# A change to a kernel

A Trainium2 kernel in Tile for eight cores. Each change is traced through the code before it is run; then its result is given, and at the end why.

## The inputs

From the reference program:

~~~python
kernel_name = 'mk_sandwich_d1_jaxref_r8_b0f2b5'
~~~

The reference program's inputs, by name, type and shape, before any split over the cores:

~~~text
L0_attn_x: bfloat16 [8, 256, 256]
L0_attn_Wq: bfloat16 [256, 256]
L0_attn_Wk: bfloat16 [256, 64]
L0_attn_Wv: bfloat16 [256, 64]
L0_attn_Wo: bfloat16 [256, 256]
L0_attn_b_out: bfloat16 [256]
L0_ffn_w_router: bfloat16 [8, 256]
L0_ffn_wg: bfloat16 [8, 640, 256]
L0_ffn_wu: bfloat16 [8, 640, 256]
L0_ffn_wd: bfloat16 [8, 256, 640]
L0_ffn_sg: bfloat16 [2, 640, 256]
L0_ffn_su: bfloat16 [2, 640, 256]
L0_ffn_sd: bfloat16 [2, 256, 640]
~~~

## The kernel

This version passes the check below.

~~~python
import numpy as np
import concourse.bass as bass
from concourse import mybir
F32 = mybir.dt.float32
BF = mybir.dt.bfloat16
H16 = mybir.dt.float16
ACT = mybir.ActivationFunctionType
ALU = mybir.AluOpType
AX = mybir.AxisListType
T, D, NH, NG, HD = 256, 256, 32, 8, 8
E, I = 8, 640
PMAX = 60000.0
FALLBACK = True
SCALE = 1.0 / np.sqrt(8.0)
NEG = -1.0e30
def input_shard_spec():
    return {"L0_attn_x": (("core_a", "core_b", "hbm"), None, None)}
def _consts():
    h = np.zeros((128, 1664), np.float32)
    h[:, 0:128] = np.eye(128)
    inv = 1.0 / 10000.0 ** (np.arange(0, HD, 2, dtype=np.float32) / HD)
    fr = np.outer(np.arange(T, dtype=np.float32), inv)
    p = np.arange(128)
    h[:, 128:128 + T] = np.cos(fr).T[p % 4]
    h[:, 128 + T:128 + 2 * T] = np.sin(fr).T[p % 4] * np.where(p % 8 < 4, -1.0, 1.0)[:, None]
    for k in range(4):
        h[:, 640 + 128 * k:768 + 128 * k] = ((p % 32) // 8 == k)[:, None]
        h[:, 1152 + 128 * k:1280 + 128 * k] = (p // 32 == k)[:, None]
    sel = np.zeros((128, 4, 128), np.float32)
    for j in range(4):
        for g in range(4):
            for d in range(8):
                sel[32 * g + 8 * j + d, j, 32 * g + d] = 1.0
    f = np.zeros((128, 142), np.float32)
    f[:, 0:128] = np.eye(128)
    for k in range(4):
        f[:, 128 + k] = (p % 32) // 8 == k
    f[:, 132] = p % 32 != 8
    f[:, 133] = -1.0 * (p % 32 == 8)
    for k in range(4):
        f[:, 134 + k] = p // 32 == k
    for tb in range(2):
        f[:, 138 + tb] = (p + 128 * tb) * 2.0 ** -7 + 2.0 ** -14
    b = np.zeros((128, 256), np.float32)
    b[:, 0:128] = np.where(p[None, :] > p[:, None], NEG, 0.0)
    b[:, 128:] = np.eye(128)
    return h, sel.reshape(128, 512), f, b
def kernel(tc, ins, outs):
    nc = tc.nc
    x_d = ins["L0_attn_x"]
    h_np, sel_np, f_np, b_np = _consts()
    import ml_dtypes
    ch_d = nc.inline_tensor(h_np.astype(np.float16), name="ch16")
    cs_d = nc.inline_tensor(sel_np.astype(np.float16), name="csel")
    cf_d = nc.inline_tensor(f_np, name="cf32")
    cb_d = nc.inline_tensor(b_np.astype(ml_dtypes.bfloat16), name="cbf")
    SYNC = mybir.DependencyInfo(mybir.DependencyClass.Sync, mybir.DependencyReason.DATA)
    with tc.sbuf_pool(name="w", bufs=1) as wp, tc.sbuf_pool(name="wk", bufs=3) as wk, \
            tc.psum_pool(name="ps", bufs=3) as ps:
        BUFS = {"s2": 3, "ms": 1, "pv": 1}
        def P(shape, dt, tag):
            return ps.tile(shape, dt, tag=tag, name=tag, bufs=BUFS[tag])
        def S2():
            return P([128, 2, 512], F32, "s2")
        MANUAL = {mybir.EngineType.PE, mybir.EngineType.Activation, mybir.EngineType.DVE, mybir.EngineType.Pool}
        msched = tc.manual_schedule(engines=MANUAL)
        msched.__enter__()
        wz = wp.tile([128, 512], H16, name="wz")
        nc.vector.memset(wz[:], 0.0)
        wbank = P([128, 512], F32, "pv")
        def warm(n):
            for _ in range(n):
                nc.tensor.matmul(wbank[:], lhsT=wz[:, 0:128], rhs=wz[:], start=True, stop=True, skip_group_check=True)
        x_sb = wp.tile([128, 2, D], BF, name="x_sb")
        wq = wp.tile([128, 2, 256], BF, name="wq")
        wkk = wp.tile([128, 2, 64], BF, name="wkk")
        wv = wp.tile([128, 2, 64], BF, name="wv")
        ch = wp.tile([128, 640], H16, name="ch")
        cm = wp.tile([128, 2, 4, 128], H16, name="cm")
        cf = wp.tile([128, f_np.shape[1]], F32, name="cf")
        cb = wp.tile([128, 256], BF, name="cb")
        cs = wp.tile([128, 4, 128], H16, name="cs")
        wo = wp.tile([128, 2, 256], BF, name="wo")
        bo = wp.tile([1, 256], BF, name="bo")
        wr = wp.tile([8, 256], BF, name="wr")
        nc.sync.dma_start(out=x_sb[:, 0, :], in_=x_d[0, 0:128])
        nc.scalar.dma_start(out=wkk[:], in_=ins["L0_attn_Wk"].rearrange("(k p) c -> p k c", p=128))
        nc.sync.dma_start(out=wq[:], in_=ins["L0_attn_Wq"].rearrange("(k p) c -> p k c", p=128))
        nc.scalar.dma_start(out=ch[:], in_=ch_d[:, 0:640])
        nc.sync.dma_start(out=x_sb[:, 1, :], in_=x_d[0, 128:256])
        nc.scalar.dma_start(out=cm[:].rearrange("p a j t -> p (a j t)"), in_=ch_d[:, 640:1664])
        nc.sync.dma_start(out=wv[:], in_=ins["L0_attn_Wv"].rearrange("(k p) c -> p k c", p=128))
        def late_loads():
            nc.gpsimd.dma_start(out=wo[:], in_=ins["L0_attn_Wo"].rearrange("(k p) c -> p k c", p=128))
            nc.gpsimd.dma_start(out=bo[:], in_=ins["L0_attn_b_out"].rearrange("(o c) -> o c", o=1))
            nc.gpsimd.dma_start(out=cf[:], in_=cf_d[:, :])
            nc.gpsimd.dma_start(out=cb[:], in_=cb_d[:, :])
            nc.gpsimd.dma_start(out=wr[:], in_=ins["L0_ffn_w_router"][:, :])
            nc.gpsimd.dma_start(out=cs[:].rearrange("p j m -> p (j m)"), in_=cs_d[:, :])
        identh = ch[:, 0:128]
        cosT = ch[:, 128:128 + T]
        sinT = ch[:, 128 + T:128 + 2 * T]
        ident32 = cf[:, 0:128]
        lo = cf[:, 138:140]
        maskb = cb[:, 0:128]
        identb = cb[:, 128:256]
        nc.scalar.preload_act_table(ACT.Exp)
        nhalf = wp.tile([128, 2], F32, name="nhalf")
        nc.gpsimd.memset(nhalf[:], -0.5)
        econ = wp.tile([128, 8], F32, name="econ")
        nc.gpsimd.memset(econ[:], float(np.exp(1.0)))
        va = wp.tile([128, 2, NG, 9], H16, name="va")
        nc.gpsimd.memset(va[:, :, :, 8:9], 1.0)
        ones = wp.tile([1, 128], BF, name="ones")
        nc.gpsimd.memset(ones[:], 1.0)
        onec = wp.tile([128, 1], BF, name="onec")
        nc.gpsimd.memset(onec[:], 1.0)
        rank = wp.tile([128, 8], F32, name="rank")
        for e in range(8):
            nc.gpsimd.memset(rank[:, e:e + 1], float(8 - e))
        warm(9)
        def ln_stats(src, name):
            mv = wk.tile([128, 2], F32, name=name + "mv")
            ve = wk.tile([128, 1], F32, name=name + "ve")
            rs = wk.tile([128, 1], F32, name=name + "rs")
            st = wk.tile([128, 6], F32, name=name + "st")
            first = nc.vector.bn_stats(out=st[:], in_=src)
            nc.vector.bn_aggr(out=mv[:], in_=st[:])
            nc.vector.tensor_scalar_add(out=ve[:], in0=mv[:, 1:2], scalar1=1e-5)
            nc.gpsimd.tensor_tensor(out=rs[:], in0=ve[:], in1=nhalf[:, 0:1], op=ALU.pow)
            return mv, rs, first
        wqk = wp.tile([128, 2, 2, 2, 256], BF, name="wqk")
        xnT = wp.tile([128, 2, T], H16, name="xnT")
        v1 = wq[:].rearrange("p k (h d) -> p k h d", d=8)
        kv = wkk[:].rearrange("p k (g d) -> p k g d", d=8)
        v2 = wqk[:, :, 1, 0, :].rearrange("p k (h d) -> p k h d", d=8)
        def ln1_apply(b, mv, rs):
            xn = wk.tile([128, D], H16, name="xn")
            nc.vector.tensor_scalar(out=xn[:], in0=x_sb[:, b, :], scalar1=mv[:, 0:1], scalar2=rs[:],
                                    op0=ALU.subtract, op1=ALU.mult)
            return xn
        def ln1_transpose(b, xn):
            tp = P([128, 2, 128], H16, "ms")
            for k in range(2):
                nc.tensor.transpose(tp[:, k, :], xn[:, 128 * k:128 * k + 128], identh)
            nc.scalar.copy(out=xnT[:, :, 128 * b:128 * b + 128], in_=tp[:])
        mv0, rs0, gate = ln_stats(x_sb[:, 0, :], "l1")
        for k in range(2):
            wka = wqk[:, k, 0, 1, :].rearrange("p (g j d) -> p g j d", g=8, j=4)
            wkr = wqk[:, k, 1, 1, :].rearrange("p (g j d) -> p g j d", g=8, j=4)
            nc.vector.tensor_copy(out=wka, in_=kv[:, k].unsqueeze(2).broadcast_to([128, 8, 4, 8]))
            nc.gpsimd.tensor_copy(out=wkr[:, :, :, 0:4], in_=kv[:, k, :, 4:8].unsqueeze(2).broadcast_to([128, 8, 4, 4]))
            nc.gpsimd.tensor_copy(out=wkr[:, :, :, 4:8], in_=kv[:, k, :, 0:4].unsqueeze(2).broadcast_to([128, 8, 4, 4]))
        nc.scalar.copy(out=v2[:, :, :, 0:4], in_=v1[:, :, :, 4:8])
        nc.scalar.copy(out=v2[:, :, :, 4:8], in_=v1[:, :, :, 0:4])
        xn0 = ln1_apply(0, mv0, rs0)
        ln1_transpose(0, xn0)
        warm(2)
        mv1, rs1, _ = ln_stats(x_sb[:, 1, :], "l1")
        xn1 = ln1_apply(1, mv1, rs1)
        late_loads()
        def tload(shape, name, src):
            t_ = wp.tile(shape, BF, name=name)
            i_ = nc.sync.dma_start_transpose(out=t_[:], in_=src)
            tc.add_manual_dep(i_.ins, gate.ins.name, SYNC, reason="weights after the first loads")
            return t_
        ffw = []
        for nm, e2 in [("s", 0)] + [("w", e) for e in range(4)]:
            g = tload([128, 2, 2 * I], f"{nm}g{e2}", ins[f"L0_ffn_{nm}g"][2 * e2:2 * e2 + 2].rearrange("e i h -> (e i) h"))
            u = tload([128, 2, 2 * I], f"{nm}u{e2}", ins[f"L0_ffn_{nm}u"][2 * e2:2 * e2 + 2].rearrange("e i h -> (e i) h"))
            d = tload([128, 5, 2 * D], f"{nm}d{e2}", ins[f"L0_ffn_{nm}d"][2 * e2:2 * e2 + 2].rearrange("e h i -> (e h) i"))
            ffw += [(g, u, d, 0), (g, u, d, 1)]
        qk = wp.tile([128, 2, 2, T], H16, name="qk")
        qbd = wp.tile([128, 2, 4, T], H16, name="qbd")
        kg = wp.tile([128, 2, 4, T], H16, name="kg")
        def project_pe(b):
            tsl = slice(128 * b, 128 * b + 128)
            pr = S2()
            prv = pr[:].rearrange("p a (q c t) -> p a q c t", q=2, c=2)
            for ar in (1, 0):
                for q in range(2):
                    for c in range(2):
                        for k in range(2):
                            w_ = wq[:, k, 128 * c:128 * c + 128] if (ar, q) == (0, 0) else wqk[:, k, ar, q, 128 * c:128 * c + 128]
                            nc.tensor.matmul(prv[:, ar, q, c, :], lhsT=w_, rhs=xnT[:, k, tsl], start=(k == 0), stop=(k == 1))
            return pr
        def rotary(b, pr):
            tsl = slice(128 * b, 128 * b + 128)
            r16 = wk.tile([128, 4, 128], H16, name="r16")
            nc.scalar.copy(out=r16[:], in_=pr[:, 1, :].rearrange("p (a t) -> p a t", a=4))
            t1 = wk.tile([128, 4, 128], H16, name="t1")
            nc.vector.tensor_tensor(out=t1[:], in0=pr[:, 0, :].rearrange("p (a t) -> p a t", a=4),
                                    in1=cosT[:, tsl].unsqueeze(1).broadcast_to([128, 4, 128]), op=ALU.mult)
            t2 = wk.tile([128, 4, 128], H16, name="t2")
            nc.vector.tensor_tensor(out=t2[:], in0=r16[:], in1=sinT[:, tsl].unsqueeze(1).broadcast_to([128, 4, 128]), op=ALU.mult)
            nc.vector.tensor_tensor(out=qk[:, :, :, tsl].rearrange("p q c t -> p (q c) t"), in0=t1[:], in1=t2[:], op=ALU.add)
            for hf in range(2):
                nc.vector.tensor_tensor(out=kg[:, hf, :, tsl], in0=qk[:, 1, hf, tsl].unsqueeze(1).broadcast_to([128, 4, 128]),
                                        in1=cm[:, 1], op=ALU.mult)
                nc.vector.tensor_tensor(out=qbd[:, hf, :, tsl], in0=qk[:, 0, hf, tsl].unsqueeze(1).broadcast_to([128, 4, 128]),
                                        in1=cm[:, 0], op=ALU.mult)
        def project_v(b):
            tsl = slice(128 * b, 128 * b + 128)
            v = P([128, 64], F32, "ms")
            for k in range(2):
                nc.tensor.matmul(v[:], lhsT=xnT[:, k, tsl], rhs=wv[:, k, :], start=(k == 0), stop=(k == 1))
            nc.scalar.copy(out=va[:, b, :, 0:8], in_=v[:].rearrange("p (g d) -> p g d", d=8))
        pr0 = project_pe(0)
        rotary(0, pr0)
        ln1_transpose(1, xn1)
        pr1 = project_pe(1)
        rotary(1, pr1)
        project_v(0)
        project_v(1)
        ctxT = wp.tile([128, 2, T], H16, name="ctxT")
        x1 = wp.tile([128, 2, D], F32, name="x1")
        xfT = wp.tile([128, 2, T], F32, name="xfT")
        xbT = wp.tile([128, 2, T], BF, name="xbT")
        every = wp.tile([128, 2, 8, D], BF, name="every")
        okt = wp.tile([128, 2, NH], BF, name="okt")
        comb = wp.tile([128, 2, 8], F32, name="comb")
        wrT = wp.tile([128, 2, 8], F32, name="wrT")
        acc = wp.tile([128, 2, D], F32, name="acc")
        res = wp.tile([128, 2, D], BF, name="res")
        jobs = [[(0, u // 4, u % 4, 0), (0, (u + 1) // 4, (u + 1) % 4, 0)] for u in range(0, 8, 2)]
        jobs += [[(1, u // 4, u % 4, 0), (1, u // 4, u % 4, 1)] for u in range(8)]
        pts, pvt = {}, {}
        def S(i):
            st = S2()
            for z, (tb, hf, gg, sb) in enumerate(jobs[i]):
                nc.tensor.matmul(st[:, z, :], lhsT=kg[:, hf, gg, 128 * sb:128 * sb + 128],
                                 rhs=qbd[:, hf, :, 128 * tb:128 * tb + 128], start=True, stop=True, skip_group_check=True)
            pt = wk.tile([128, 2, 512], H16, name="pt", bufs=6)
            nc.scalar.activation(out=pt[:], in_=st[:], func=ACT.Exp, scale=float(SCALE))
            z0 = 0 if tb == 0 else 1
            sel = pt[:, z0:2, :].rearrange("p z (j t) -> p (z j) t", j=4)
            nc.gpsimd.affine_select(out=sel, in_=sel, pattern=[[0, 4 * (2 - z0)], [1, 128]], compare_op=ALU.is_ge,
                                    fill=0.0, base=0, channel_multiplier=-1)
            pts[i] = pt
        def V(i):
            pt = pts[i]
            for z, (tb, hf, gg, sb) in enumerate(jobs[i]):
                if sb != tb:
                    continue
                if tb not in pvt:
                    pvt[tb] = P([128, NH, 9], F32, "pv")
                for j in range(4):
                    for s2 in range(tb + 1):
                        nc.tensor.matmul(pvt[tb][:, 16 * hf + 4 * gg + j, :], lhsT=pt[:, s2 if tb else z, 128 * j:128 * j + 128],
                                         rhs=va[:, s2, 4 * hf + gg, :], start=(s2 == 0), stop=(s2 == tb))
        def check(tb, pv):
            hi = wk.tile([128, NH], F32, name="hi")
            nc.vector.tensor_scalar(out=hi[:], in0=pv[:, :, 8], scalar1=PMAX, scalar2=None, op0=ALU.is_le)
            nc.vector.scalar_tensor_tensor(out=okt[:, tb, :], in0=pv[:, :, 8], scalar=lo[:, tb:tb + 1], in1=hi[:],
                                           op0=ALU.is_ge, op1=ALU.mult)
        def post(tb, pv):
            tsl = slice(128 * tb, 128 * tb + 128)
            rc = wk.tile([128, NH], F32, name="rc")
            nc.vector.reciprocal(out=rc[:], in_=pv[:, :, 8])
            ctx = wk.tile([128, NH, 8], H16, name="ctx")
            nc.vector.tensor_tensor(out=ctx[:], in0=pv[:, :, 0:8], in1=rc[:].unsqueeze(2).broadcast_to([128, NH, 8]), op=ALU.mult)
            check(tb, pv)
            yield
            cp = P([128, 2, 128], H16, "ms")
            for k in range(2):
                nc.tensor.transpose(cp[:, k, :], ctx[:].rearrange("p h d -> p (h d)")[:, 128 * k:128 * k + 128], identh)
            nc.vector.tensor_copy(out=ctxT[:, :, tsl], in_=cp[:])
            yield
            ao = P([128, D], F32, "ms")
            nc.tensor.matmul(ao[:], lhsT=ones[:], rhs=bo[:], start=True, stop=False)
            for k in range(2):
                nc.tensor.matmul(ao[:], lhsT=ctxT[:, k, tsl], rhs=wo[:, k, :], start=False, stop=(k == 1))
            mv, rs, _ = ln_stats(ao[:], "l2")
            yield
            an = wk.tile([128, D], F32, name="an")
            nc.vector.tensor_scalar(out=an[:], in0=ao[:], scalar1=mv[:, 0:1], scalar2=rs[:], op0=ALU.subtract, op1=ALU.mult)
            nc.vector.tensor_tensor(out=x1[:, tb, :], in0=an[:], in1=x_sb[:, tb, :], op=ALU.add)
            mv, rs, _ = ln_stats(x1[:, tb, :], "l3")
            yield
            xnf = wk.tile([128, D], F32, name="xnf")
            nc.vector.tensor_scalar(out=xnf[:], in0=x1[:, tb, :], scalar1=mv[:, 0:1], scalar2=rs[:],
                                    op0=ALU.subtract, op1=ALU.mult)
            yield
            xp = P([128, 2, 128], F32, "ms")
            for k in range(2):
                nc.tensor.transpose(xp[:, k, :], xnf[:, 128 * k:128 * k + 128], ident32)
            nc.vector.tensor_copy(out=xbT[:, :, tsl], in_=xp[:])
            nc.vector.tensor_copy(out=xfT[:, :, tsl], in_=xp[:])
            yield
            lg = P([128, 8], F32, "ms")
            for k in range(2):
                nc.tensor.matmul(lg[:], lhsT=xfT[:, k, tsl], rhs=wrT[:, k, :], start=(k == 0), stop=(k == 1))
            nl = wk.tile([128, 8], F32, name="nl")
            nc.vector.tensor_scalar_mul(out=nl[:], in0=lg[:], scalar1=-1.0)
            sc = wk.tile([128, 8], F32, name="sc")
            nc.gpsimd.tensor_tensor(out=sc[:], in0=econ[:], in1=nl[:], op=ALU.pow)
            yield
            nc.vector.tensor_scalar_add(out=sc[:], in0=sc[:], scalar1=1.0)
            nc.vector.reciprocal(out=sc[:], in_=sc[:])
            cur = sc
            sels = []
            for r in range(2):
                mx = wk.tile([128, 1], F32, name="mx")
                nc.vector.reduce_max(out=mx[:], in_=cur[:], axis=AX.X)
                eq = wk.tile([128, 8], F32, name="eq")
                nc.vector.scalar_tensor_tensor(out=eq[:], in0=cur[:], scalar=mx[:], in1=rank[:], op0=ALU.is_equal, op1=ALU.mult)
                k1 = wk.tile([128, 1], F32, name="k1")
                nc.vector.reduce_max(out=k1[:], in_=eq[:], axis=AX.X)
                oh = wk.tile([128, 8], F32, name="oh")
                nc.vector.tensor_scalar(out=oh[:], in0=eq[:], scalar1=k1[:], scalar2=None, op0=ALU.is_equal)
                sels.append((mx, oh))
                if r == 0:
                    cur = wk.tile([128, 8], F32, name="cur2")
                    nc.vector.scalar_tensor_tensor(out=cur[:], in0=oh[:], scalar=-4.0, in1=sc[:], op0=ALU.mult, op1=ALU.add)
                yield
            tot = wk.tile([128, 1], F32, name="tot")
            nc.vector.tensor_tensor(out=tot[:], in0=sels[0][0][:], in1=sels[1][0][:], op=ALU.add)
            nc.vector.reciprocal(out=tot[:], in_=tot[:])
            sel = wk.tile([128, 8], F32, name="sel")
            nc.vector.tensor_tensor(out=sel[:], in0=sels[0][1][:], in1=sels[1][1][:], op=ALU.add)
            nc.vector.scalar_tensor_tensor(out=comb[:, tb, :], in0=sel[:], scalar=tot[:], in1=sc[:], op0=ALU.mult, op1=ALU.mult)
            yield
        def step(g, n=1):
            for _ in range(n):
                next(g, None)
        def ffn(order, after):
            act = {}
            chunks = [(tb, 2 * p + q, c) for p, tb in order for q in range(2) for c in range(5)]
            pend = []
            seen = []
            def down(tb, n):
                if n == 0:
                    return
                ns = (0, 1) if n == 1 else (n,)
                y = P([128, D], F32, "ms" if len(seen) > 11 and len(seen) % 2 else "pv")
                seen.append(n)
                for m in ns:
                    _, _, dT, q = ffw[m]
                    for c in range(5):
                        nc.tensor.matmul(y[:], lhsT=act[tb, m, c], rhs=dT[:, c, D * q:D * q + D],
                                         start=(m == ns[0] and c == 0), stop=(m == n and c == 4))
                if n == 1:
                    nc.vector.tensor_copy(out=acc[:, tb, :], in_=y[:])
                else:
                    nc.vector.scalar_tensor_tensor(out=acc[:, tb, :], in0=y[:], scalar=comb[:, tb, n - 2:n - 1],
                                                   in1=acc[:, tb, :], op0=ALU.mult, op1=ALU.add)
                if (tb, n) in after:
                    after[tb, n]()
            for i in range(0, len(chunks), 4):
                gu = S2()
                grp = chunks[i:i + 4]
                for z, (tb, n, c) in enumerate(grp):
                    gT, uT, _, q = ffw[n]
                    for a, w in ((0, gT), (1, uT)):
                        for k in range(2):
                            nc.tensor.matmul(gu[:, a, 128 * z:128 * z + 128], lhsT=w[:, k, I * q + 128 * c:I * q + 128 * c + 128],
                                             rhs=xbT[:, k, 128 * tb:128 * tb + 128], start=(k == 0), stop=(k == 1))
                m = 128 * len(grp)
                s_ = wk.tile([128, 512], BF, name="silu")
                nc.scalar.activation(out=s_[:, 0:m], in_=gu[:, 0, 0:m], func=ACT.Silu)
                a_ = wk.tile([128, 512], BF, name="act", bufs=10)
                nc.vector.tensor_tensor(out=a_[:, 0:m], in0=s_[:, 0:m], in1=gu[:, 1, 0:m], op=ALU.mult)
                for z, key in enumerate(grp):
                    act[key] = a_[:, 128 * z:128 * z + 128]
                if pend:
                    down(*pend.pop(0))
                for tb, n, c in grp:
                    if c == 4:
                        pend.append((tb, n))
                yield
            for key in pend:
                down(*key)
        def final(tb):
            mv, rs, _ = ln_stats(acc[:, tb, :], "l4")
            fn = wk.tile([128, D], F32, name="fn")
            nc.vector.tensor_scalar(out=fn[:], in0=acc[:, tb, :], scalar1=mv[:, 0:1], scalar2=rs[:], op0=ALU.subtract, op1=ALU.mult)
            nc.vector.tensor_tensor(out=res[:, tb, :], in0=fn[:], in1=x1[:, tb, :], op=ALU.add)
            cc.remote_dma_broadcast_einops(every[:, tb], res[:, tb, :], remote_sem=cc.sems[tb], repeat="R p f -> S p R f")
            cc.wait_inc(cc.sems[tb], 16, acquire=[every[:, tb]])
            nc.sync.dma_start(out=outs[0].rearrange("r (b p) d -> b p r d", p=128)[tb], in_=every[:, tb])
        for i in range(4):
            S(i)
        wrp = P([128, 2, 8], BF, "ms")
        for k in range(2):
            nc.tensor.transpose(wrp[:, k, :], wr[:, 128 * k:128 * k + 128], identb[0:8, 0:8])
        nc.vector.tensor_copy(out=wrT[:], in_=wrp[:])
        V(0)
        S(4)
        V(1)
        S(5)
        V(2)
        S(6)
        V(3)
        p0 = post(0, pvt[0])
        step(p0)
        S(7)
        step(p0)
        V(4)
        S(8)
        step(p0)
        V(5)
        S(9)
        V(6)
        step(p0)
        S(10)
        V(7)
        S(11)
        V(8)
        V(9)
        step(p0)
        V(10)
        step(p0)
        V(11)
        check(1, pvt[1])
        okp = P([1, 2 * NH], F32, "ms")
        nc.tensor.matmul(okp[:], lhsT=onec[:], rhs=okt[:].rearrange("p a b -> p (a b)"), start=True, stop=True)
        oks = wp.tile([1, 1], F32, name="oks")
        nc.vector.reduce_sum(out=oks[:], in_=okp[:], axis=AX.X)
        bad = wp.tile([1, 1], mybir.dt.int32, name="bad")
        nc.vector.tensor_scalar(out=bad[:], in0=oks[:], scalar1=-1.0, scalar2=float(2 * NH * 128), op0=ALU.mult, op1=ALU.add)
        msched.__exit__(None, None, None)
        def safe_attention(tb, kaug, pv):
            tsl = slice(128 * tb, 128 * tb + 128)
            nj = 4 if tb == 0 else 2
            for hf in range(2):
                mt = wp.tile([128, 4, 128], BF, name=f"m{tb}{hf}")
                nc.gpsimd.memset(mt[:], 0.0)
                for gg in range(4):
                    rows = slice(32 * gg, 32 * gg + 32)
                    for j0 in range(0, 4, nj):
                        s_ = S2()[:, 0, :].rearrange("p (j s) -> p j s", j=nj)
                        nc.tensor.matmul(s_[:, :, 128 * tb:128 * tb + 128], lhsT=identb,
                                         rhs=maskb.unsqueeze(1).broadcast_to([128, nj, 128]),
                                         start=True, stop=True, skip_group_check=True)
                        for jj in range(nj):
                            nc.tensor.matmul(s_[:, jj, :], lhsT=qbd[rows, hf, j0 + jj, tsl], rhs=qk[rows, 1, hf, 0:512 // nj],
                                             start=False, stop=True, skip_group_check=True)
                        nc.vector.reduce_max(out=mt[:, j0:j0 + nj, 32 * gg + 8], in_=s_, axis=AX.X)
                rp = P([128, 4, 128], F32, "ms")
                for j in range(4):
                    nc.tensor.matmul(rp[:, j, :], lhsT=cs[:, j, :], rhs=qk[:, 0, hf, tsl], start=True, stop=False)
                    nc.tensor.matmul(rp[:, j, :], lhsT=mt[:, j, :], rhs=identb, start=False, stop=True)
                qa = wk.tile([128, 4, 128], H16, name="qa")
                nc.scalar.copy(out=qa[:], in_=rp[:])
                for gg in range(4):
                    rows = slice(32 * gg, 32 * gg + 32)
                    pts = []
                    for sb in range(tb + 1):
                        st = S2()
                        nc.tensor.matmul(st[:, 0, :], lhsT=kaug[rows, hf, 128 * sb:128 * sb + 128], rhs=qa[rows],
                                         start=True, stop=True)
                        pt = wk.tile([128, 4, 128], H16, name="spt", bufs=6)
                        nc.scalar.activation(out=pt[:], in_=st[:, 0, :].rearrange("p (j t) -> p j t", j=4), func=ACT.Exp, scale=float(SCALE))
                        if sb == tb:
                            nc.gpsimd.affine_select(out=pt[:], in_=pt[:], pattern=[[0, 4], [1, 128]], compare_op=ALU.is_ge,
                                                    fill=0.0, base=0, channel_multiplier=-1)
                        pts.append(pt)
                    for j in range(4):
                        h = 16 * hf + 4 * gg + j
                        for sb in range(tb + 1):
                            nc.tensor.matmul(pv[:, h, :], lhsT=pts[sb][:, j, :], rhs=va[:, sb, 4 * hf + gg, :],
                                             start=(sb == 0), stop=(sb == tb))
        if FALLBACK:
            unsafe = nc.values_load(bad[0:1, 0:1], min_val=0, max_val=2 * NH * 128)
            with tc.If(unsafe > 0, preferred_fallthrough_block=False, name="unsafe"):
                kaug = wp.tile([128, 2, T], H16, name="kaug")
                nc.vector.tensor_scalar(out=kaug[:], in0=qk[:, 1], scalar1=cf[:, 132:133], scalar2=cf[:, 133:134],
                                        op0=ALU.mult, op1=ALU.add)
                safe_attention(0, kaug, pvt[1])
                step(post(0, pvt[1]), 6)
                safe_attention(1, kaug, pvt[1])
        with tc.manual_schedule(engines=MANUAL):
            ORDER = [(0, 0), (1, 0), (2, 0), (0, 1), (1, 1), (2, 1), (3, 0), (4, 0), (3, 1), (4, 1)]
            AFTER = {(0, 9): lambda: final(0), (1, 9): lambda: final(1)}
            f = ffn(ORDER, AFTER)
            p1 = post(1, pvt[1])
            step(p1)
            step(f)
            step(p0)
            for i in range(14):
                step(p1)
                step(f)
                step(p0)
            coll = tc.collective(replica_groups=[list(range(8))], shared_outs=[every[:]], sems=2)
            cc = coll.__enter__()
            for _ in f:
                pass
            coll.__exit__(None, None, None)
~~~

## The check

Each version is built for the chip and then run in the instruction-level simulator with its race detector on. The run must end, and the outputs must be finite and agree with the reference within bounds. A version can fail by a data race, a semaphore race, a deadlock, NaN or inf, wrong values, a read of memory that it has not written, or a refusal by the build. The simulator fills memory that was never written with NaN and refuses most reads of bytes that still belong to an earlier tile. Tile gives a tile its slot at its first write; tiles of one tag take their slots in the order in which the code first writes them, while other ready work may be reordered; a deadlock over slots is found when the kernel is built.

## Change 1, to the kernel above

~~~diff
--- before.py
+++ after.py
@@ -65,6 +65,7 @@
         MANUAL = {mybir.EngineType.PE, mybir.EngineType.Activation, mybir.EngineType.DVE, mybir.EngineType.Pool}
         msched = tc.manual_schedule(engines=MANUAL)
         msched.__enter__()
+        res = wp.tile([128, 2, D + 2], BF, name="res")
         wz = wp.tile([128, 512], H16, name="wz")
         nc.vector.memset(wz[:], 0.0)
         wbank = P([128, 512], F32, "pv")
@@ -114,6 +115,7 @@
         ones = wp.tile([1, 128], BF, name="ones")
         nc.gpsimd.memset(ones[:], 1.0)
         onec = wp.tile([128, 1], BF, name="onec")
+        nc.gpsimd.memset(res[:, 0, D:D + 2], 0.0)
         nc.gpsimd.memset(onec[:], 1.0)
         rank = wp.tile([128, 8], F32, name="rank")
         for e in range(8):
@@ -216,12 +218,11 @@
         x1 = wp.tile([128, 2, D], F32, name="x1")
         xfT = wp.tile([128, 2, T], F32, name="xfT")
         xbT = wp.tile([128, 2, T], BF, name="xbT")
-        every = wp.tile([128, 2, 8, D], BF, name="every")
+        every = wp.tile([128, 2, 8, D + 2], BF, name="every")
         okt = wp.tile([128, 2, NH], BF, name="okt")
         comb = wp.tile([128, 2, 8], F32, name="comb")
         wrT = wp.tile([128, 2, 8], F32, name="wrT")
         acc = wp.tile([128, 2, D], F32, name="acc")
-        res = wp.tile([128, 2, D], BF, name="res")
         jobs = [[(0, u // 4, u % 4, 0), (0, (u + 1) // 4, (u + 1) % 4, 0)] for u in range(0, 8, 2)]
         jobs += [[(1, u // 4, u % 4, 0), (1, u // 4, u % 4, 1)] for u in range(8)]
         pts, pvt = {}, {}
@@ -323,7 +324,8 @@
         def step(g, n=1):
             for _ in range(n):
                 next(g, None)
-        def ffn(order, after):
+        ORDER = [(0, 0), (1, 0), (2, 0), (0, 1), (1, 1), (2, 1), (3, 0), (4, 0), (3, 1), (4, 1)]
+        def ffn(order):
             act = {}
             chunks = [(tb, 2 * p + q, c) for p, tb in order for q in range(2) for c in range(5)]
             pend = []
@@ -344,8 +346,8 @@
                 else:
                     nc.vector.scalar_tensor_tensor(out=acc[:, tb, :], in0=y[:], scalar=comb[:, tb, n - 2:n - 1],
                                                    in1=acc[:, tb, :], op0=ALU.mult, op1=ALU.add)
-                if (tb, n) in after:
-                    after[tb, n]()
+                if n == 9:
+                    final[0](tb)
             for i in range(0, len(chunks), 4):
                 gu = S2()
                 grp = chunks[i:i + 4]
@@ -370,55 +372,76 @@
                 yield
             for key in pend:
                 down(*key)
-        def final(tb):
-            mv, rs, _ = ln_stats(acc[:, tb, :], "l4")
-            fn = wk.tile([128, D], F32, name="fn")
-            nc.vector.tensor_scalar(out=fn[:], in0=acc[:, tb, :], scalar1=mv[:, 0:1], scalar2=rs[:], op0=ALU.subtract, op1=ALU.mult)
-            nc.vector.tensor_tensor(out=res[:, tb, :], in0=fn[:], in1=x1[:, tb, :], op=ALU.add)
-            cc.remote_dma_broadcast_einops(every[:, tb], res[:, tb, :], remote_sem=cc.sems[tb], repeat="R p f -> S p R f")
-            cc.wait_inc(cc.sems[tb], 16, acquire=[every[:, tb]])
-            nc.sync.dma_start(out=outs[0].rearrange("r (b p) d -> b p r d", p=128)[tb], in_=every[:, tb])
+        final = [None]
+        def exchange(every, res, f):
+            with tc.collective(replica_groups=[list(range(8))], shared_outs=[every[:]], sems=2) as cc:
+                def fin(tb):
+                    mv, rs, _ = ln_stats(acc[:, tb, :], "l4")
+                    fn = wk.tile([128, D], F32, name="fn")
+                    nc.vector.tensor_scalar(out=fn[:], in0=acc[:, tb, :], scalar1=mv[:, 0:1], scalar2=rs[:],
+                                            op0=ALU.subtract, op1=ALU.mult)
+                    nc.vector.tensor_tensor(out=res[:, tb, 0:D], in0=fn[:], in1=x1[:, tb, :], op=ALU.add)
+                    cc.remote_dma_broadcast_einops(every[:, tb], res[:, tb, :], remote_sem=cc.sems[tb], repeat="R p f -> S p R f")
+                    cc.wait_inc(cc.sems[tb], 16, acquire=[every[:, tb]])
+                    nc.sync.dma_start(out=outs[0].rearrange("r (b p) d -> b p r d", p=128)[tb], in_=every[:, tb, :, 0:D])
+                final[0] = fin
+                for _ in f:
+                    pass
         for i in range(4):
             S(i)
         wrp = P([128, 2, 8], BF, "ms")
         for k in range(2):
             nc.tensor.transpose(wrp[:, k, :], wr[:, 128 * k:128 * k + 128], identb[0:8, 0:8])
         nc.vector.tensor_copy(out=wrT[:], in_=wrp[:])
+        S(4)
         V(0)
-        S(4)
+        S(5)
         V(1)
-        S(5)
+        S(6)
         V(2)
-        S(6)
+        S(7)
         V(3)
         p0 = post(0, pvt[0])
         step(p0)
-        S(7)
+        S(8)
         step(p0)
         V(4)
-        S(8)
+        S(9)
         step(p0)
         V(5)
-        S(9)
+        S(10)
         V(6)
         step(p0)
-        S(10)
+        S(11)
         V(7)
-        S(11)
+        step(p0)
         V(8)
         V(9)
-        step(p0)
         V(10)
         step(p0)
+        f = ffn(ORDER)
+        step(f)
         V(11)
-        check(1, pvt[1])
-        okp = P([1, 2 * NH], F32, "ms")
-        nc.tensor.matmul(okp[:], lhsT=onec[:], rhs=okt[:].rearrange("p a b -> p (a b)"), start=True, stop=True)
-        oks = wp.tile([1, 1], F32, name="oks")
-        nc.vector.reduce_sum(out=oks[:], in_=okp[:], axis=AX.X)
+        p1 = post(1, pvt[1])
+        step(p1)
+        step(f)
+        step(p0, 2)
+        for i in range(14):
+            step(p1)
+            step(f)
+            step(p0, 2)
+        okf = wp.tile([128, 1], F32, name="okf")
+        nc.vector.reduce_sum(out=okf[:], in_=okt[:].rearrange("p a b -> p (a b)"), axis=AX.X)
+        nc.vector.tensor_scalar(out=res[:, 1, D:D + 2], in0=okf[:].broadcast_to([128, 2]), scalar1=float(2 * NH), scalar2=None,
+                                op0=ALU.not_equal)
+        exchange(every, res, f)
+        msched.__exit__(None, None, None)
+        anyb = wp.tile([128, 1], BF, name="anyb")
+        nc.vector.reduce_max(out=anyb[:], in_=every[:, 1, :, D], axis=AX.X)
+        okp = P([1, 1], F32, "ms")
+        nc.tensor.matmul(okp[:], lhsT=anyb[:], rhs=onec[:], start=True, stop=True)
         bad = wp.tile([1, 1], mybir.dt.int32, name="bad")
-        nc.vector.tensor_scalar(out=bad[:], in0=oks[:], scalar1=-1.0, scalar2=float(2 * NH * 128), op0=ALU.mult, op1=ALU.add)
-        msched.__exit__(None, None, None)
+        nc.vector.tensor_copy(out=bad[:], in_=okp[:])
         def safe_attention(tb, kaug, pv):
             tsl = slice(128 * tb, 128 * tb + 128)
             nj = 4 if tb == 0 else 2
@@ -461,28 +484,17 @@
                             nc.tensor.matmul(pv[:, h, :], lhsT=pts[sb][:, j, :], rhs=va[:, sb, 4 * hf + gg, :],
                                              start=(sb == 0), stop=(sb == tb))
         if FALLBACK:
-            unsafe = nc.values_load(bad[0:1, 0:1], min_val=0, max_val=2 * NH * 128)
+            unsafe = nc.values_load(bad[0:1, 0:1], min_val=0, max_val=128)
             with tc.If(unsafe > 0, preferred_fallthrough_block=False, name="unsafe"):
                 kaug = wp.tile([128, 2, T], H16, name="kaug")
                 nc.vector.tensor_scalar(out=kaug[:], in0=qk[:, 1], scalar1=cf[:, 132:133], scalar2=cf[:, 133:134],
                                         op0=ALU.mult, op1=ALU.add)
-                safe_attention(0, kaug, pvt[1])
-                step(post(0, pvt[1]), 6)
-                safe_attention(1, kaug, pvt[1])
-        with tc.manual_schedule(engines=MANUAL):
-            ORDER = [(0, 0), (1, 0), (2, 0), (0, 1), (1, 1), (2, 1), (3, 0), (4, 0), (3, 1), (4, 1)]
-            AFTER = {(0, 9): lambda: final(0), (1, 9): lambda: final(1)}
-            f = ffn(ORDER, AFTER)
-            p1 = post(1, pvt[1])
-            step(p1)
-            step(f)
-            step(p0)
-            for i in range(14):
-                step(p1)
-                step(f)
-                step(p0)
-            coll = tc.collective(replica_groups=[list(range(8))], shared_outs=[every[:]], sems=2)
-            cc = coll.__enter__()
-            for _ in f:
-                pass
-            coll.__exit__(None, None, None)
+                for tb in range(2):
+                    pv = P([128, NH, 9], F32, "pv")
+                    safe_attention(tb, kaug, pv)
+                    for _ in post(tb, pv):
+                        pass
+                res2 = wp.tile([128, 2, D + 2], BF, name="res2")
+                nc.vector.memset(res2[:, :, D:D + 2], 0.0)
+                every2 = wp.tile([128, 2, 8, D + 2], BF, name="every2")
+                exchange(every2, res2, ffn(ORDER))
~~~

### Trace

1. Hunks in order.
- `res` becomes `[128, 2, D + 2]` bf16 and is declared first.
- A Pool memset writes `res[:, 0, D:D + 2]`.
- `every` becomes `[128, 2, 8, D + 2]`, and the old `res` goes.
- `ORDER` moves up. `ffn` loses `after` and calls `final[0](tb)` at n == 9.
- `exchange` wraps the collective and the final norm.
- S runs one unit further ahead of V. `f` starts before V(11), and p0, p1 and f interleave in the first manual schedule.
- `okf` and a flag in `res[:, 1, D:D + 2]` replace the local `oks`. `bad` now derives from `every`.
- The fallback recomputes attention, `post` and `ffn` with new `pv`, `res2`, `every2` and a second collective.

2. Are the 258 columns that are sent all written? `fin` writes `res[:, tb, 0:D]`. For tb = 0, columns 256 and 257 come from the memset. For tb = 1 they come from the `tensor_scalar` with `not_equal`, issued before `exchange(every, res, f)`. In the branch, `nc.vector.memset(res2[:, :, D:D + 2], 0.0)` covers both blocks. No NaN travels.

3. Do sender and receiver shapes agree? `every[:, tb]` is [128, 8, 258] and `res[:, tb, :]` is [128, 258], one block for each R. The output DMA takes `every[:, tb, :, 0:D]`, [128, 8, 256], which matches `b p r d` at one b.

4. `pt` has 6 slots. S(0..3), then S(4), makes five live before V(0); S(5) follows V(0), and S(8) follows V(3), with units 4 to 8 live. S(11) follows V(6), with 7 to 11 live. Five is the peak, so no slot wait closes a cycle. The three `s2` slots free at each exp, which waits on its own matmuls and, from S(6) on, on a `pt` slot that a V written earlier frees.

5. Tag `pv` has one bank. V(4) first writes `pvt[1]`. The readers of `pvt[0]` are all in stage 1 of p0 (`rc`, `ctx`, `check`), issued by `step(p0)` after V(3), ahead of V(4). The next `pv` tile is `y` in a `down` with n = 1. Its readers-before condition is p1 stage 1, issued before the second f step, while that `down` comes in the fourth. The branch no longer uses `pvt[1]`; it takes `pv = P([128, NH, 9], F32, "pv")`.

6. Does f start on unwritten `xbT`? The p0 steps before `f = ffn(ORDER)` come after V(3), S(8), S(9), V(6), V(7) and V(10): six. Stage 6 writes `xbT` block 0. The first group reads tb = 0 only, so this holds.

7. Block 1 of `xbT`: (0, 1) starts at chunk 30, in group 8 (chunks 28 to 31). p1 has stage 1 before f2; in the loop, trip i runs stage i + 2 and then f(i + 3). Group 8 is i = 5, after stage 7, and stage 6 was the write.

8. `comb`: block 0 is written in p0 stage 10. Stages 7 and 8 run before the loop, 9 and 10 in trip 0, before f4. The first reader, `down(0, 2)`, is popped in f5, because n = 2 ends at chunk 14 in f4. For block 1, stage 10 is trip 8; (1, 1) starts at chunk 40, in f11, also trip 8, and its `down` comes later still.

9. Tag `ms` has one bank, and `ao` lives from stage 3 to stage 4. For p0 the span is V(5), S(10), V(6), with no `ms` tile. For p1 it runs from trip 1 to trip 2: f4's `down` takes `pv` because `seen` is empty, and p0 ended in trip 0. The other `ms` tiles are read in the stage that writes them. `len(seen) > 11` comes long after p1 ends. No deadlock over this slot.

10. Can `final[0]` be None when called? Sixteen groups run before `exchange`, chunks 0 to 63. n = 9 for tb 0 is chunks 75 to 79, in group 20, and for tb 1 the last. `final[0] = fin` precedes the loop over f. In the branch `fin` is rebound, with `every2` and `res2`.

11. Flag arithmetic. `okt` holds 0 or 1 for 2 x 32 entries; both blocks are written by then, since `check(1)` is p1 stage 1. The sum goes to fp32 `okf`, and 64 means safe; `float(2 * NH)` is 64. `reduce_max` over eight ranks gives `anyb` in {0, 1}, and the matmul with `onec` sums 128 partitions, so at most 128, which matches `max_val=128`. The bf16 operands are [128, 1], the PSUM output is fp32, and VectorE copies to int32 in SBUF. The operands are legal.

12. Does `reduce_max` read `every` before remote data lands? `cc.wait_inc(cc.sems[tb], 16, acquire=[every[:, tb]])` stands between the sends and any reader, and the read names `every[:, 1, :, D]`, inside the acquired region. The second exchange targets `every2`, so no peer overwrites `every` during the read.

13. Is the conditional collective uniform? Each core reduces the flags of all eight ranks, so each computes the same `bad`. Either all enter or none do; a core cannot be left waiting for an absent peer.

14. In the branch, `post` runs to its end for both blocks and rewrites `x1`, `xbT`, `comb` and `okt`, whose earlier readers are tracked by Tile. The branch lies outside the manual schedule. In written order `act` needs about four of its 10 slots at once, so a valid schedule exists. How the builder treats a collective inside `tc.If` is in no printed line.

15. Space. FFN weights take 15 x 5120 B = 75 KiB; other persistent tiles about 34; `every`, `every2`, `res`, `res2`, `kaug` and masks about 24; the `wk` pool about 58. That is near 191 KiB, against the roughly 208 KiB the Trainium skill's SBUF page calls usable. The margin exceeds 5 KiB.

16. ACT order: all Exp units, S(11) last, come before the first Silu of f1. On PE, f1 sits ahead of V(11) but waits only on exp releases, weights and `xbT`, none of which depends on V(11). No cycle across engines.

17. Weighing. No fault was found on the printed lines. The riskiest new access is the VectorE read of `every[:, 1, :, D]` outside the collective, closed by the `wait_inc` that acquires `every[:, tb]`. What stays open is the builder's handling of the second collective in the conditional. The forecast is a pass, with a build refusal or a hang as the remaining risk.

Verdict before the run: it passes the check (chance of passing: 73 in 100).

### Result

The version passed the check.

## Why change 1 passed

A near version read memory that it had not written, or went out of bounds:

~~~text
concourse.bass_interp.WorkerFailure: Worker process crashed during simulation: 1 (exit code 1), 2 (exit code 1), 3 (exit code 1), 4 (exit code 1), 5 (exit code 1), 6 (exit code 1), 7 (exit code 1), 8 (exit code 1)
Worker 1 raised RuntimeError: Attempt to read data for sbuf tensor comb_307 (id: 68) accessed memory that's uninitialized
(The other workers' errors are in this exception's `raised`, and on stderr.)
~~~

From that version to this one:

~~~diff
--- before.py
+++ after.py
@@ -426,9 +426,9 @@
         step(p1)
         step(f)
-        step(p0)
+        step(p0, 2)
         for i in range(14):
             step(p1)
             step(f)
-            step(p0)
+            step(p0, 2)
         okf = wp.tile([128, 1], F32, name="okf")
         nc.vector.reduce_sum(out=okf[:], in_=okt[:].rearrange("p a b -> p (a b)"), axis=AX.X)
~~~

The easiest place to break was `comb`: f now starts one group earlier, so with single steps of p0 the routed sum of block 0 would overtake the router. `post` writes `comb[:, tb, :]` only in its tenth stage. Six stages of p0 run before `f = ffn(ORDER)`. With `step(p0, 2)`, stages 7 and 8 come before the loop and 9 and 10 in trip 0, so block 0 of `comb` is complete before f4.

Its first reader is `down(0, 2)`. Chunk 14 ends n = 2 in f4, and the pair is popped in f5, which is in trip 2.

The near version has `step(p0)` in both places: stage 7 before the loop, 8 in trip 0, 9 in trip 1, and 10 in trip 2, after `step(f)` has already issued f5. Its `scalar=comb[:, tb, n - 2:n - 1]` is then issued ahead of the writer, so nothing makes the read wait for that write. The message names `comb_307` as uninitialized, which fits; it names only the tensor, but by this count `down(0, 2)` is the only read of `comb` issued before its writer, since `down(0, 3)` is popped in f6. The rule comes from the code's issue order and the message.

The flag path also holds: `cc.wait_inc(cc.sems[tb], 16, acquire=[every[:, tb]])` makes the later read of `every` on this core wait for eight senders at 2 each.

On a chip. No chip run of this version is shown, and a pass in the simulator leaves that open.

The trace in hindsight. The forecast was right. Step 8 decided it: it put stages 9 and 10 in trip 0 and the first `comb` reader in f5, and the recount agrees. Step 10 has a slip: chunk 75 falls in group 19 and only 76 to 79 in group 20, and the `down` that calls `final[0]` is popped in group 21, still after `final[0] = fin`. Step 17 ranked the `every` read as riskiest; the near run shows that the `comb` schedule was the tighter place, though step 8 had closed it. Step 14 left the second collective inside `tc.If` to unseen builder behaviour; the build's acceptance settles that doubt. Whether this run took the branch is not shown. The space total in step 15 rested partly on estimates, and the build accepted it.

To carry over. When generators are interleaved by hand and one is started earlier, number the stage that writes each shared tile and the step that first reads it, and check that the write is issued first in every trip.
